# A change to a kernel

A Trainium2 kernel in raw Bass for eight cores. Each change is traced through the code before it is run; then its result is given, and at the end why.

## The inputs

From the reference program:

~~~python
kernel_name = 'mk_prb_d1_jaxref_4096_1995b4'
~~~

The reference program's inputs, by name, type and shape, before any split over the cores:

~~~text
L0_attn_x: float32 [1, 8192, 4096]
L0_attn_Wq: float32 [4096, 4096]
L0_attn_bq: float32 [4096]
L0_attn_Wk: float32 [4096, 4096]
L0_attn_bk: float32 [4096]
L0_attn_Wv: float32 [4096, 4096]
L0_attn_bv: float32 [4096]
L0_attn_bias_weight: float32 [16, 3]
L0_ffn_weight: float32 [4096, 4096]
~~~

## The kernel

This version passes the check below. Parts that the changes do not touch are left out, as marked.

~~~python
import contextlib
import math
import numpy as np
import ml_dtypes
import concourse.bass as bass
import concourse.mybir as mybir
F32 = mybir.dt.float32
BF16 = mybir.dt.bfloat16
A = mybir.AluOpType
AX = mybir.AxisListType.X
ACT = mybir.ActivationFunctionType
BF = ml_dtypes.bfloat16
L = 8192
DM = 4096
FS = 512
HD = 256
NM = 16
KCH = 32
NG = 8
NS = 16
MCN = 64
EPS = 1e-5
MAGIC = 12582912.0
KB = 1024
LA = 2
WSLOT = 12
TM = 3
# ... lines 28 to 57 left out
def build():
# ... lines 59 to 66 left out
    d_wf = nc.dram_tensor("wf", [DM, DM], F32, kind="ExternalInput").ap()
# ... lines 68 to 79 left out
    d_rows = nc.dram_tensor("rows_scr", [3, L], F32, kind="Internal").ap()
# ... lines 81 to 84 left out
    def at(name, shape, dtype, off):
        end = off + int(np.prod(shape[1:])) * mybir.dt.size(dtype)
        assert end <= ARENA_PP, (name, end)
        return nc.alloc_sbuf_tensor_at(name, shape, dtype, offset=base + off)
    RA, RB, RC, RD, RE, RF = (0, 32 * KB, 64 * KB + 256, 96 * KB + 256, 128 * KB + 256, 160 * KB + 256)
    RG = RF + 32 * KB
    wkT = at("wkT", [128, KCH, FS], BF16, RA)
    wqT = at("wqT", [128, KCH, FS], BF16, RB)
    wvT = at("wvT", [128, KCH, FS], BF16, RC)
    K_res = at("Kres", [128, 2, L], BF16, RA)
    V_res = at("Vres", [128, MCN, HD + 2], BF16, RB)
    wiT = at("wiT", [128, KCH, FS], BF16, RC)
    xn = [at(f"xn{i}", [128, KCH, 512], BF16, (RD, RE)[i]) for i in range(2)]
    xi = [at(f"xi{i}", [128, KCH, 512], BF16, (RD, RE)[i]) for i in range(2)]
    wqb = [at(f"wqb{i}", [128, 4, 512], BF16, RE + 4 * KB * i) for i in range(8)]
    wkl = [at(f"wkl{i}", [128, 2048], F32, (RE if i < 4 else RB - 32 * KB) + 8 * KB * i) for i in range(8)]
    ring = [at(f"ring{i}", [128, 2048], F32, RF + 8 * KB * i) for i in range(4)]
    ringb = [at(f"ringb{i}", [128, 2048], BF16, RF + 8 * KB * i) for i in range(4)]
    first = [at(f"first{i}", [128, 2048], F32, RC + 8 * KB * i) for i in range(4)]
    firstb = [at(f"firstb{i}", [128, 2048], BF16, RC + 8 * KB * i) for i in range(4)]
    stg = at("stg", [128, 2048], BF16, RG)
# ... lines 106 to 113 stand in the diff
    xs = [at(f"xs{i}", [128, HD], F32, RE + KB * i) for i in range(4)]
    yt = [at(f"yt{i}", [128, FS], F32, RF + 16 * KB + 2 * KB * i) for i in range(4)]
    _pk = [RG + 8 * KB + 256]
    def sb(n, s, d):
        off = _pk[0]
        t = at(n, s, d, off)
        _pk[0] = off + ((int(np.prod(s[1:])) * mybir.dt.size(d) + 31) // 32) * 32
        return t
    bv_bc = sb("bv_bc", [128, FS], F32)
    wfp = sb("wfp", [128, 64], F32)
    ones_f = sb("ones_f", [128, 128], F32)
    wft = sb("wft", [128, 1], F32)
    s_wcol = sb("s_wcol", [128, 1], F32)
    r_wcol = sb("r_wcol", [128, 1], F32)
    rec = sb("rec", [128, 4], F32)
# ... lines 129 to 134 stand in the diff
    sx_all = sb("sx_all", [128, 64], F32)
    rmul = sb("rmul", [128, 64], F32)
    ones_b = sb("ones_b", [128, 128], BF16)
    c_T = sb("c_T", [128, 256], BF16)
    bkT = sb("bkT", [128, 4], F32)
    bqT = sb("bqT", [128, 4], F32)
    bqTb = sb("bqTb", [128, 4], BF16)
    bqe = sb("bqe", [128, 4], F32)
    c_eps = sb("c_eps", [128, 1], F32)
    nmx = sb("nmx", [128, 4, NM], F32)
    nqk = sb("nqk", [128, 2], F32)
    nsr = sb("nsr", [128, 2], F32)
    eb = sb("eb", [128, 1], F32)
    st_bn = sb("st_bn", [128, 48], F32)
    st_mv = sb("st_mv", [128, 8, 2], F32)
# ... lines 150 to 155 stand in the diff
    c_bwT = at("c_bwT", [3, 2], F32, RA + 30 * KB + 768)
    c_A = at("c_A", [2, 64], F32, RA + 31 * KB)
    c_Abf = at("c_Abf", [2, 64], BF16, RA + 31 * KB + 256)
    es = contextlib.ExitStack()
# ... lines 160 to 166 stand in the diff
    s_bqm, s_bqe = sem("BQM"), sem("BQE")
    s_ld = [sem(f"LD{i}") for i in range(4)]
    s_vself, s_aself, s_pself = sem("VSELF"), sem("ASELF"), sem("PSELF")
# ... lines 170 to 178 left out
    s_mean, s_rs = sem("MEANS"), sem("RSTDS")
    s_rowm, s_rowr, s_rowf = sem("MEANROW"), sem("RSTDROW"), sem("RMULROW")
    s_bcm, s_bcr, s_bc2 = sem("MEANBC"), sem("RSTDBC"), sem("FFNBC")
    s_xc, s_sc, s_rm = sem("CENTRED"), sem("SCALED"), sem("RMUL")
    s_fold = sem("FOLD")
# ... lines 184 to 190 stand in the diff
    s_one = sem("VONES")
    s_q2 = [sem(f"Q2LD{i}") for i in range(2)]
    s_sr, s_ex, s_pv, s_ac, s_ae = sem("SCORE"), sem("EXP"), sem("PV"), sem("ACCDONE"), sem("ACCEV")
# ... lines 194 to 206 left out
    tiles = [("tm", 0, g) for g in range(4)]
    tiles += [("wq", 0, g) for g in range(4)]
    tiles += [("wv", 0, g) for g in range(8)]
    tiles += [("tm", m, g) for m in range(1, TM + 1) for g in range(8)]
    def units_of(m):
        if m < 4:
            return range(16 + 5 * (m - 2), 21 + 5 * (m - 2))
        return range(26 + 4 * (m - 4), min(30 + 4 * (m - 4), 4 * NM))
    plan = {}
    for m in range(2, NM):
# ... lines 217 to 226 stand in the diff
    def ring_free(t):
        if t[0] == "tm":
            u = 4 * t[1] + t[2] // 2
            if t[1] >= TM:
                return (s_rg, ranged(u)) if early_range(t[1], t[2] // 2) else (s_bs, 2 * u + t[2] % 2 + 1)
            return (s_xnt[1], u + 1) if t[2] % 2 else (s_tg, 8 * u + 8)
        if t[0] == "fm":
            return s_xc, 8 * (t[1] - TM) + t[2] + 1
# ... lines 235 to 237 left out
    def landed(t):
        if t[0] == "tm" and t[1] == 0 and t[2] >= 4:
# ... lines 240 to 244 left out
    def tm_tile(m, g):
        if m == 0 and g >= 4:
            return first[g - 4], firstb[g - 4]
        n = pos["tm", m, g]
        return ring[n % 4], ringb[n % 4]
# ... lines 250 to 271 stand in the diff
    def ring2_free(t):
        if t[0] == "xi":
            return s_xit, 8 * t[1] + t[2] + 1
        return s_t2, others.index(t) + 1
    flat3 = [("xi", lt, g) for lt in range(1, NS) for g in range(8)]
    pos3 = {t: n for n, t in enumerate(flat3)}
# ... lines 278 to 283 stand in the diff
        return (s_ac, 4 * (s + 1)) if mc == MCN - 1 else (s_pv, 63 * s + mc + 1)
    def tile_src(t):
        kind, m, g = t
        if kind == "fm":
# ... lines 288 to 290 left out
        if kind == "tm":
            r = (4 * m + g // 2) * 128
            return d_x[r:r + 128, (g % 2) * 2048:(g % 2 + 1) * 2048]
        if kind == "wf":
# ... lines 295 to 303 left out
    def sync_prog(e):
        for g in range(4):
            load(e, ("tm", 0, g))
        for g in range(4, 8):
            e.dma_start(out=first[g - 4][:], in_=tile_src(("tm", 0, g))).then_inc(s_tf[g - 4], 16)
# ... lines 309 to 314 left out
        for t in tiles[pos["tm", 1, 0]:]:
# ... lines 316 to 324 left out
        def q_load(s):
            h, lt = divmod(s, NS)
            e.dma_start(out=q2[s % 2][:], in_=d_qscr[h * HD:(h + 1) * HD, lt * 512:(lt + 1) * 512].rearrange(
                "(a p) t -> p a t", p=128)).then_inc(s_q2[s % 2], 16)
        e.wait_ge(s_xc, 8 * (NM - TM))
        e.wait_ge(s_bs, 8 * NM)
# ... lines 331 to 335 left out
        q_load(0)
# ... lines 337 to 340 left out
        for c in range(7):
            v_chunk(0, c)
        for sl in range(4):
# ... lines 344 to 358 stand in the diff
                            e.wait_ge(s_yst[lc], 16 * s)
                        else:
                            e.wait_ge(s_pg, 12 * NM)
                        e.dma_start(out=xs[lc][:], in_=d_xsl[r:r + 128, 0:HD]).then_inc(s_xs[lc], 16)
        for c in range(8):
            i = 15 * MCN + 8 * c + 7
            e.wait_ge(s_sr, i + 1)
# ... lines 366 to 382 left out
        for s in range(NS, 2 * NS):
            lt = s - NS
            e.wait_ge(s_sr, MCN * s)
            if s + 1 < 2 * NS:
                q_load(s + 1)
            for lc in range(4):
                if lt + 1 < NS:
# ... lines 390 to 392 left out
        for lc in range(4):
            e.wait_ge(s_out[lc], 16 * NS)
    def vector_prog(e):
        nv = [0]
        def then_self(inst):
            nv[0] += 1
            inst.then_inc(s_vself, 1)
        def wait_self():
            e.wait_ge(s_vself, nv[0])
        e.memset(c_eps[:], EPS)
        e.memset(ones_b[:], 1.0)
        e.memset(c_T[:], 0.0).then_inc(s_ini, 1)
        def bilinear():
            e.wait_ge(s_cst, 16 * 7)
            e.wait_ge(s_amm, 1)
            then_self(e.tensor_mul(out=c_A[:], in0=pb[7][0:2, 0:64], in1=c_rc[:]))
            wait_self()
            then_self(e.tensor_add(out=c_A[:], in0=c_A[:], in1=c_dc[:]))
            then_self(e.tensor_copy(out=bqTb[:], in_=bqT[:]))
            wait_self()
            e.tensor_copy(out=c_Abf[:], in_=c_A[:]).then_inc(s_abf, 1)
        def range_half(src, g, last):
            then_self(e.reduce_max(out=mx2[:, g % 2, g // 2:g // 2 + 1], in_=src, axis=AX))
            e.tensor_reduce(out=mn2[:, g % 2, g // 2:g // 2 + 1], in_=src, axis=AX, op=A.min).then_inc(last, 1)
        def moments(m, lc):
            u = 4 * m + lc
            if u:
                e.wait_ge(s_mv, u)
            for h in range(2):
                e.wait_ge(*landed(("tm", m, 2 * lc + h)))
                src = tm_tile(m, 2 * lc + h)[0]
                for i in range(4):
                    j = h * 4 + i
                    inst = e.bn_stats(out=st_bn[:, j * 6:j * 6 + 6], in_=src[:, i * 512:(i + 1) * 512])
                    if i < 3:
                        then_self(inst)
                    else:
                        inst.then_inc(s_bs, 1)
            wait_self()
            e.wait_ge(s_bs, 2 * u + 2)
            if u >= 8:
                e.wait_ge(s_sd, u - 7)
            e.bn_aggr(out=st_mv[:, u % 8, :], in_=st_bn[:]).then_inc(s_mv, 1)
        def means(m, lc):
            u = 4 * m + lc
            e.wait_ge(s_mv, u + 1)
            e.tensor_copy(out=stat[:, m, 1, lc:lc + 1], in_=st_mv[:, u % 8, 0:1]).then_inc(s_mean, 1)
        def rstds(m, lc):
            u = 4 * m + lc
            e.wait_ge(s_sd, u + 1)
            e.reciprocal(out=stat[:, m, 0, lc:lc + 1], in_=st_sd[:, u % 8:u % 8 + 1]).then_inc(s_rs, 1)
        def spread(m, lc):
            if not early_range(m, lc):
                return
            for h in range(2):
                src = tm_tile(m, 2 * lc + h)[0][:]
                then_self(e.reduce_max(out=mx2[:, h, lc:lc + 1], in_=src, axis=AX))
                inst = e.tensor_reduce(out=mn2[:, h, lc:lc + 1], in_=src, axis=AX, op=A.min)
                if h == 0:
                    then_self(inst)
                else:
                    inst.then_inc(s_rg, 1)
            wait_self()
            e.wait_ge(s_rg, ranged(4 * m + lc))
            then_self(e.tensor_max(out=stat[:, m, 2, lc:lc + 1], in0=mx2[:, 0, lc:lc + 1], in1=mx2[:, 1, lc:lc + 1]))
            then_self(e.tensor_tensor(out=stat[:, m, 3, lc:lc + 1], in0=mn2[:, 0, lc:lc + 1],
                                      in1=mn2[:, 1, lc:lc + 1], op=A.min))
        def normed_tokens(m, lc):
            u = 4 * m + lc
            means(m, lc)
            rstds(m, lc)
            e.wait_ge(s_mean, u + 1)
            e.wait_ge(s_rs, u + 1)
            halves = tm_tile(m, 2 * lc), tm_tile(m, 2 * lc + 1)
            for h in range(2):
                if u:
                    e.wait_ge(s_tg, 8 * u - 4 + 4 * h)
                if h:
                    e.wait_ge(s_xnt[0], u + 1)
# ... lines 472 to 482 stand in the diff
        def centre(m, g):
            t = ring[pos["fm", m, g] % 4]
            p, part = g % 2, g // 2
            e.wait_ge(*landed(("fm", m, g)))
            if g == 0:
                e.wait_ge(s_bcm, 16 * (m - TM + 1))
                e.wait_ge(s_pg, 12 * (m - 1))
            e.tensor_tensor(out=xn[m % 2][:, 8 * part:8 * part + 8, 256 * p:256 * p + 256],
                            in0=chunks(t, 256), in1=bc[:, 1:2, 256 * p:256 * p + 256].broadcast_to([128, 8, 256]),
                            op=A.subtract).then_inc(s_xc, 1)
        def scale(m, r):
            n = 12 * m + r
            if r == 0:
# ... lines 496 to 501 stand in the diff
            spread(u // 4, u % 4)
        for lc in range(4):
            moments(0, lc)
            normed_tokens(0, lc)
# ... lines 506 to 511 left out
        def fold_evict(k):
            e.wait_ge(s_fold, k + 1)
# ... lines 514 to 573 stand in the diff
        e.reduce_max(out=nqk[:, 1:2], in_=nmx[:, 2:4, :].rearrange("p a b -> p (a b)"), axis=AX).then_inc(s_nq, 1)
        e.wait_ge(s_nsq, 1)
        then_self(e.tensor_mul(out=eb[:], in0=nsr[:, 0:1], in1=nsr[:, 1:2]))
# ... lines 577 to 579 left out
        def normalise(s):
            h, lt = divmod(s, NS)
            for lc in range(4):
                e.wait_ge(s_ae, 4 * s + lc + 1)
                then_self(e.reciprocal(out=rec[:, lc:lc + 1], in_=accs[:, lc, HD:HD + 1]))
            for lc in range(4):
# ... lines 586 to 589 left out
                e.scalar_tensor_tensor(out=dst, in0=accs[:, lc, 0:HD], scalar=rec[:, lc:lc + 1], in1=dst,
                                       op0=A.mult, op1=A.add).then_inc(s_nrm, 1)
        def stats2_end(s):
            wait_self()
# ... lines 594 to 600 stand in the diff
            then_self(e.tensor_sub(out=tmpa[:], in0=hi, in1=mean))
            then_self(e.tensor_sub(out=tmpb[:], in0=mean, in1=lo))
            wait_self()
            then_self(e.tensor_max(out=tmpa[:], in0=tmpa[:], in1=tmpb[:]))
            wait_self()
            then_self(e.tensor_mul(out=tmpa[:], in0=tmpa[:], in1=rstd))
            wait_self()
            then_self(e.tensor_scalar(out=sx_all[:, cols], in0=tmpa[:], scalar1=1.0 / 127.0, scalar2=1e-8,
                                      op0=A.mult, op1=A.max))
            wait_self()
# ... lines 611 to 616 stand in the diff
        def weight_scale():
            e.wait_ge(s_wfm, 1)
            then_self(e.tensor_scalar_mul(out=s_wcol[:], in0=pb[7][:, 0:1], scalar1=1.0 / (DM * DM)))
            wait_self()
            then_self(e.tensor_scalar_add(out=r_wcol[:], in0=s_wcol[:], scalar1=1e-8))
            wait_self()
            then_self(e.reciprocal(out=r_wcol[:], in_=r_wcol[:]))
            wait_self()
        def wi_group(t, g):
            then_self(e.tensor_scalar(out=t, in0=t, scalar1=r_wcol[:], scalar2=1.0,
                                      op0=A.mult, op1=A.min))
            wait_self()
            then_self(e.tensor_scalar(out=t, in0=t, scalar1=-1.0, scalar2=MAGIC, op0=A.max, op1=A.add))
            wait_self()
            e.tensor_scalar(out=wiT[:, 4 * g:4 * g + 4, :], in0=t, scalar1=MAGIC, scalar2=None,
                            op0=A.subtract).then_inc(s_t2, 1)
        def xi_tile(t, lt, g):
# ... lines 634 to 641 left out
            if lt == 1 and g == 0:
                for c in range(4):
                    e.wait_ge(s_yst[c], 16 * NS)
            if lt >= 2:
                e.wait_ge(s_ff, 4 * (lt - 2) + 2 * p + 2)
            e.tensor_scalar(out=xi[lt % 2][:, 8 * part:8 * part + 8, cols], in0=x_, scalar1=MAGIC, scalar2=MAGIC,
                            op0=A.add, op1=A.subtract).then_inc(s_xit, 1)
        for s in range(NS):
            if s == WSLOT:
                weight_scale()
            for k, t in enumerate(tiles2[s]):
                n = pos2[t]
                src = ring[n % 3][:]
                e.wait_ge(s_l2[n % 3], 16 * (n // 3 + 1))
                if t[0] == "tm":
                    range_half(src, t[2], s_t2)
                elif t[0] == "wf":
                    e.tensor_reduce(out=wfp[:, t[2]:t[2] + 1], in_=src, axis=AX, op=A.add,
                                    apply_absolute_value=True).then_inc(s_t2, 1)
                elif t[0] == "wi":
# ... lines 662 to 672 stand in the diff
        then_self(e.tensor_scalar_mul(out=sx_all[:], in0=sx_all[:], scalar1=s_wcol[:]))
        wait_self()
# ... lines 675 to 678 left out
        def ffn_out(lt, lc):
# ... lines 680 to 682 left out
            e.scalar_tensor_tensor(out=yt[lc][:], in0=pb[7][:], scalar=sx_all[:, n:n + 1], in1=yt[lc][:],
                                   op0=A.mult, op1=A.add).then_inc(s_y, 1)
        for lt in range(NS):
            normalise(NS + lt - 1)
            for lc in range(4):
                if lt + 1 < NS:
# ... lines 689 to 692 left out
    def scalar_prog(e):
        def std(m, lc):
            u = 4 * m + lc
            e.wait_ge(s_mv, u + 1)
            if u >= 8:
                e.wait_ge(s_rs, u - 7)
            e.activation(out=st_sd[:, u % 8:u % 8 + 1], in_=st_mv[:, u % 8, 1:2], func=ACT.Sqrt, bias=c_eps[:]).then_inc(s_sd, 1)
        def evict(m, r):
            n = 12 * m + r
            sl = n % 4
            if m >= TM and r < 8:
                e.wait_ge(s_sc, 8 * (m - TM) + r + 1)
            else:
                e.wait_ge(s_pg, n + 1)
            if m >= TM and r == 8:
                e.wait_ge(s_rs, 4 * m + 4)
            if n >= 4:
                e.wait_ge(s_ob[sl], 16 * (n // 4))
            src = pb[n % 6][:]
            if r < 8:
# ... lines 713 to 721 stand in the diff
                e.activation(out=ob[sl][:], in_=src, func=ACT.Copy,
                             scale=stat[:, m, 0, r - 8:r - 7]).then_inc(s_ev, 1)
            e.wait_ge(s_ev, n + 1)
            if r < 8:
                scr = d_kscr if r < 4 else d_qscr
                dst = scr[(r % 4) * 128:(r % 4 + 1) * 128, m * 512:(m + 1) * 512]
            else:
                dst = d_vscr[m * 512 + (r - 8) * 128:m * 512 + (r - 7) * 128, :]
            e.dma_start(out=dst, in_=ob[sl][:]).then_inc(s_ob[sl], 16)
        def wk_cast(g):
# ... lines 732 to 734 left out
            e.copy(out=wkT[:, 4 * g:4 * g + 4, :], in_=chunks(wkl[g], 512)).then_inc(s_wkc, 1)
        def tr_evict(m, lc):
            for q in range(8):
                t = 8 * (4 * m + lc) + q
                e.wait_ge(s_tg, t + 1)
                e.copy(out=xn[m % 2][:, 4 * q:4 * q + 4, lc * 128:(lc + 1) * 128],
                       in_=pb[tr_bank(m, t)][:].rearrange("p (a b) -> p a b", b=128)).then_inc(s_te, 1)
        for lc in range(4):
            std(0, lc)
            tr_evict(0, lc)
        for g in range(8):
            wk_cast(g)
        for r in range(4):
# ... lines 748 to 768 stand in the diff
        std(2, 1)
        for r in range(4):
            evict(1, r)
        for lc in range(4):
            tr_evict(2, lc)
            evict(1, 4 + 2 * lc)
# ... lines 775 to 790 stand in the diff
                e.wait_ge(s_ac, 4 * s + lc + 1)
                if s:
# ... lines 793 to 795 left out
                e.copy(out=accs[:, lc, :], in_=pb[lc][:, 0:HD + 1]).then_inc(s_ae, 1)
        for i in range(2 * NS * MCN):
            s, mc = divmod(i, MCN)
            e.wait_ge(s_sr, i + 1)
            if i >= 4:
                e.wait_ge(*pv_done(i - 4))
            e.activation(out=expS[i % 4][:], in_=pb[s_bank[i % 3]][:], func=ACT.Exp, bias=eb[:]).then_inc(s_ex, 1)
            if mc == 1 and s:
                acc_evict(s - 1)
        acc_evict(2 * NS - 1)
    def tensor_prog(e):
        e.wait_ge(s_cst, 16 * 7)
        e.matmul(pb[7][0:2, 0:64], c_bwT[:], c_bivf[:], start=True, stop=True).then_inc(s_amm, 1)
        def bias_mm():
            e.wait_ge(s_tdma, 16 * 32)
            e.wait_ge(s_abf, 1)
            for j in range(4):
                inst = e.matmul(pb[7][:, j:j + 1], c_T[:, (j // 2) * 128:(j // 2 + 1) * 128], bqTb[:, j:j + 1],
                                start=True, stop=True)
            inst.then_inc(s_bqm, 1)
        def bank_free(n):
            if n >= 6:
                e.wait_ge(s_ev, n - 5)
                k = n - 6
                m, r = divmod(k, 12)
                if r < 8:
                    e.wait_ge(s_sq, 8 * m + r + 1)
        def proj_group(m, r, w, k):
# ... lines 824 to 831 left out
            return e.matmul(pb[n % 6][:], lhs, rhs, start=(k == 0), stop=(k == KCH - 1))
        def streamed(m, r0, w, ready):
            for r in range(r0, r0 + 4):
                bank_free(12 * m + r)
            for g in range(8):
                ready(g)
                for k in range(4 * g, 4 * g + 4):
                    for r in range(r0, r0 + 4):
                        inst = proj_group(m, r, w, k)
                        if k == KCH - 1:
                            inst.then_inc(s_pg, 1)
        def transpose_group(m, t):
# ... lines 844 to 846 left out
                e.wait_ge(s_xnt[h], u + 1)
            prior = t - len(t_bank[m])
# ... lines 849 to 856 stand in the diff
                f = 4 * (q % 4) + j
                inst = e.matmul(pb[tr_bank(m, t)][:, j * 128:(j + 1) * 128], src[:, f * 128:(f + 1) * 128], c_id[:],
                                start=(j == 0), stop=(j == 3))
            inst.then_inc(s_tg, 1)
        def transpose_unit(m, lc):
            for q in range(8):
                transpose_group(m, 8 * (4 * m + lc) + q)
        def by_group(m, r, w):
            bank_free(12 * m + r)
            for k in range(KCH):
                if m == 1 and r % 2 == 0 and k % 4 == 0:
                    transpose_group(2, 8 * (8 + r // 2 - 2) + k // 4)
                if m >= TM and r == 0 and k % 8 == 0:
                    e.wait_ge(s_xc, 8 * (m - TM) + 2 * (k // 8) + 2)
                inst = proj_group(m, r, w, k)
# ... lines 872 to 885 stand in the diff
                k = 4 * g + kk
                if k >= 4:
                    e.wait_ge(s_fev[k % 2], (k - 4) // 2 + 1)
                if k == 1:
                    e.wait_ge(s_bqe, 1)
                if k == 2:
                    e.wait_ge(s_ev, 3)
                    e.wait_ge(s_sq, 3)
                if k == 3:
                    e.wait_ge(s_ev, 4)
                    e.wait_ge(s_sq, 4)
                for oc in range(4):
                    inst = e.matmul(pb[f_bank[k % 4]][:, oc * 128:(oc + 1) * 128],
# ... lines 899 to 901 left out
                inst.then_inc(s_fold, 1)
        def tokens_ready(m):
            e.wait_ge(s_te, 32 * (m + 1))
        def k_halves(m):
# ... lines 906 to 912 stand in the diff
                for r in range(4):
                    for k in range(KCH):
                        inst = e.matmul(pb[(12 * m + r) % 6][:, cols], wkT[:, k, r * 128:(r + 1) * 128],
                                        xn[m % 2][:, k, cols], start=(hf == 0 and k == 0),
                                        stop=(hf == 1 and k == KCH - 1))
                    if hf == 1:
                        inst.then_inc(s_pg, 1)
        def k_ready0(g):
            e.wait_ge(s_wkc, g + 1)
        def q_ready0(g):
            if g + 2 < 8:
                fold(g + 2)
            for i in range(2):
# ... lines 926 to 933 stand in the diff
                    transpose_unit(0, lc)
                tokens_ready(0)
# ... lines 936 to 939 left out
                streamed(0, 4, wqT, q_ready0)
                norm_mm(0, 0)
                norm_mm(0, 1)
                streamed(0, 8, wvT, v_ready0)
            else:
                if m == 1:
                    k_halves(1)
                elif m == 2:
# ... lines 948 to 956 stand in the diff
                e.wait_ge(s_q2[s % 2], 16 * (s // 2 + 1))
            if s in (0, NS) and mc % 8 == 0:
                e.wait_ge(s_kc[mc // 8], 16 * (s // NS + 1))
            if i == 0:
                e.wait_ge(s_nr, 4 * NM)
            if i == 1:
                e.wait_ge(s_ev, 12 * NM)
            if i >= 3:
                e.wait_ge(s_ex, i - 2)
            for d in range(2):
                inst = e.matmul(pb[s_bank[i % 3]][:], K_res[:, d, mc * 128:(mc + 1) * 128], q2[s % 2][:, d, :],
                                start=(d == 0), stop=(d == 1))
            inst.then_inc(s_sr, 1)
        def pv(i):
            s, mc = divmod(i, MCN)
# ... lines 972 to 974 left out
            if s in (0, NS) and mc % 8 == 0:
                e.wait_ge(s_vc[mc // 8], 16 * (s // NS + 1))
            for lc in range(4):
                if mc == 0 and s:
                    e.wait_ge(s_ae, 4 * (s - 1) + lc + 1)
                inst = e.matmul(pb[lc][:, 0:HD + 1], expS[i % 4][:, lc * 128:(lc + 1) * 128], V_res[:, mc, 0:HD + 1],
                                start=(mc == 0), stop=(mc == MCN - 1))
                if mc == MCN - 1:
                    inst.then_inc(s_ac, 1)
            if mc < MCN - 1:
                inst.then_inc(s_pv, 1)
        def ffn(lt, lc):
# ... lines 987 to 992 left out
            for k in range(KCH):
                inst = e.matmul(pb[7][:], xi[lt % 2][:, k, lc * 128:(lc + 1) * 128], wiT[:, k, :],
                                start=(k == 0), stop=(k == KCH - 1))
            inst.then_inc(s_ff, 1)
# ... lines 997 to 999 left out
        for i in range(NI):
            s, mc = divmod(i, MCN)
            if i == WSLOT * MCN:
                e.wait_ge(s_wfs, 1)
                e.matmul(pb[7][:, 0:1], ones_f[:], wft[:], start=True, stop=True).then_inc(s_wfm, 1)
            if s >= NS and mc % 16 == 0:
                ffn(s - NS, mc // 16)
# ... lines 1007 to 1009 left out
    def gpsimd_prog(e):
        for dst, src in ((c_bwT, d_bwT), (c_bivf, d_bivf), (c_rc, d_rc), (c_dc, d_dc), (bkT, d_bk), (bqT, d_bq),
                         (c_id, d_id)):
            e.dma_start(out=dst[:], in_=src).then_inc(s_cst, 16)
        e.wait_ge(*landed(("tm", 0, 5)))
# ... lines 1015 to 1018 left out
        for g in range(4, 8):
            e.wait_ge(*((s_xnt[1], g // 2 + 1) if g % 2 else (s_tg, 8 * (g // 2) + 8)))
# ... lines 1021 to 1050 stand in the diff
        e.dma_start(out=bv_bc[:], in_=d_bv[0:1, :].partition_broadcast(128)).then_inc(s_bvl, 16)
        e.wait_ge(s_bvl, 16)
        def y0_store(s):
            for lc in range(4):
# ... lines 1055 to 1063 stand in the diff
                        ).then_inc(s_bc2, 16)
        for s in range(NS):
            if s:
                y0_store(s - 1)
# ... lines 1068 to 1077 stand in the diff
            r = lt * 512 + lc * 128
            e.wait_ge(s_nrm, 64 + n + 1)
            e.dma_start(out=d_out[r:r + 128, :], in_=yt[lc][:]).then_inc(s_out[lc], 16)
        def y_bias(lt, lc):
            e.wait_ge(s_yl[lc], 32 * (lt + 1))
# ... lines 1083 to 1088 stand in the diff
            for lc in range(4):
                if lt:
                    out_store(lt - 1, lc)
            for lc in range(4):
                y_bias(lt, lc)
        for lc in range(4):
            out_store(NS - 1, lc)
# ... lines 1096 to 1102 left out
def make_in_maps(inputs, ncore=8):
# ... lines 1104 to 1112 left out
    wf = np.ascontiguousarray(np.asarray(inputs["L0_ffn_weight"], np.float32))
# ... lines 1114 to 1118 left out
    for c in range(ncore):
        sl = slice(FS * c, FS * (c + 1))
        m = dict(
# ... lines 1122 to 1128 left out
            wf=wf,
# ... lines 1130 to 1150 left out
~~~

## The check

Each version is built for the chip and then run in the instruction-level simulator with its race detector on. The run must end, and the outputs must be finite and agree with the reference within bounds. A version can fail by a data race, a semaphore race, a deadlock, NaN or inf, wrong values, a read of memory that it has not written, or a refusal by the build. The simulator fills memory that was never written with NaN and refuses most reads of bytes that still belong to an earlier tile.

## Change 1, to the kernel above

~~~diff
--- before.py
+++ after.py
@@ -106,8 +106,7 @@
     bc = at("bc", [128, 2, 512], F32, RG)
     c_id = at("c_id", [128, 128], BF16, RB + 32 * KB)
     ob = [at(f"ob{i}", [128, 512], BF16, RG + 4 * KB + KB * i) for i in range(4)]
-    sq = [at(f"sq{i}", [128, 512], BF16, RG + 8 * KB + KB * i) for i in range(2)]
-    sqs = [at(f"sqs{i}", [128, 512], BF16, RG + 10 * KB + KB * i) for i in range(2)]
+    sq = [at(f"sq{i}", [128, 512], BF16, RG + 8 * KB + KB * i) for i in range(4)]
     expS = [at(f"expS{i}", [128, 512], BF16, RF + 24 * KB + KB * i) for i in range(4)]
     q2 = [at(f"q2{i}", [128, 2, 512], BF16, RF + 28 * KB + 2 * KB * i) for i in range(2)]
     accs = at("accs", [128, 4, HD + 1], F32, RG + 4 * KB)
@@ -129,6 +128,7 @@
     tmpa = sb("tmpa", [128, 4], F32)
     tmpb = sb("tmpb", [128, 4], F32)
     tmpr = sb("tmpr", [128, 4], F32)
+    frow = [sb(f"frow{i}", [128, 32], F32) for i in range(4)]
     assert _pk[0] <= RG + 12 * KB
     _pk[0] = RG + 12 * KB
     stat = sb("stat", [128, NM, 4, 4], F32)
@@ -150,6 +150,7 @@
     st_sd = sb("st_sd", [128, 8], F32)
     mx2 = sb("mx2", [128, 2, 4], F32)
     mn2 = sb("mn2", [128, 2, 4], F32)
+    prow = sb("prow", [128, 32], F32)
     c_bivf = at("c_bivf", [3, 64], F32, RA + 30 * KB)
     c_rc = at("c_rc", [2, 64], F32, RA + 30 * KB + 256)
     c_dc = at("c_dc", [2, 64], F32, RA + 30 * KB + 512)
@@ -160,7 +161,7 @@
     pb = [es.enter_context(nc.psum_tensor(f"pb{i}", [128, 512], F32)) for i in range(8)]
     s_bank = (6, 4, 5)
     f_bank = (6, 7, 2, 3)
-    t_bank = ((4, 5, 6), (4, 5, 6, 7), (6,))
+    t_bank = ((4, 5, 6), (0, 1), (6,))
     def sem(name):
         return es.enter_context(nc.semaphore(name))
     s_cst, s_abf, s_amm, s_tdma, s_ini = sem("CST"), sem("ABF"), sem("AMM"), sem("TDMA"), sem("INI")
@@ -184,7 +185,8 @@
     s_fev = [sem(f"FOLDEV{i}") for i in range(2)]
     s_pg, s_ev = sem("PROJGROUP"), sem("PROJEV")
     s_ob = [sem(f"OBSTORE{i}") for i in range(4)]
-    s_sq, s_sqs, s_nm, s_nr = sem("SQUARE"), sem("SQSUM"), sem("NORMMM"), sem("NORMRED")
+    s_sq, s_nm, s_nr = sem("SQUARE"), sem("NORMMM"), sem("NORMRED")
+    s_pr, s_fr = sem("PROJROWS"), sem("FFNROWS")
     s_nq, s_nsq, s_eb = sem("NORMMAX"), sem("NORMSQRT"), sem("EXPBIAS")
     s_kc = [sem(f"KCHUNK{i}") for i in range(8)]
     s_vc = [sem(f"VCHUNK{i}") for i in range(8)]
@@ -217,10 +219,9 @@
         tm = [("tm", u // 4, 2 * (u % 4) + h) for u in units_of(m) for h in range(2)] if m < NM - 2 else []
         fm = [("fm", m + 1, g) for g in range(8)] if m + 1 < NM else []
         if m == 2:
-            order = tm[:8] + [t for p in zip(fm, tm[8:]) for t in p] + fm[len(tm) - 8:]
+            order = tm[:4] + [t for p in zip(fm, tm[4:6]) for t in p] + fm[2:] + tm[6:]
         else:
-            n = min(len(tm), 8)
-            order = [t for p in zip(fm, tm) for t in p] + tm[n:] + fm[n:]
+            order = [t for p in zip(fm, tm[:4]) for t in p] + fm[len(tm[:4]):] + tm[4:]
         plan[m] = order
         tiles += order
     pos = {t: n for n, t in enumerate(tiles)}
@@ -250,22 +251,25 @@
     def wq_tile(g):
         return first[g - 4] if g >= 4 else ring[pos["wq", 0, g] % 4]
     def early_range(m, lc):
-        return m >= 7 and lc < 2
+        return m >= 6 and lc >= 2
     def ranged(u):
         return sum(early_range(v // 4, v % 4) for v in range(u + 1))
+    late = [u for u in range(4 * NM) if not early_range(u // 4, u % 4)]
     tiles2, nwf = [], 0
     for s in range(NS):
-        per = [("tm", s, g) for g in range(8) if not early_range(s, g // 2)]
-        for k in range(3 if s < 7 else 9):
-            if nwf < 64:
-                per.insert(2 * k + 1, ("wf", 0, nwf))
-                nwf += 1
+        n = 3 if s < WSLOT else 2
+        per = [("tm", u // 4, 2 * (u % 4) + h) for u in late[:n] for h in range(2)]
+        late = late[n:]
+        for k in range(min(6, 64 - nwf)):
+            per.insert(2 * k + 1, ("wf", 0, nwf))
+            nwf += 1
         if s == WSLOT:
             per += [("wi", 0, g) for g in range(8)]
         if s > WSLOT:
             per += [("xi", 0, g) for g in range(8) if g // 4 == s - WSLOT - 1]
         tiles2.append(per)
-    assert nwf == 64
+    assert nwf == 64 and not late
+    last_late = {m: max(g for per in tiles2 for k, m_, g in per if k == "tm" and m_ == m) for m in range(NM)}
     flat2 = [t for per in tiles2 for t in per]
     pos2 = {t: n for n, t in enumerate(flat2)}
     others = [t for t in flat2 if t[0] != "xi"]
@@ -278,6 +282,8 @@
     def norm_bank(m, j):
         return 7 if m == 1 else 6 + j % 2
     def tr_bank(m, t):
+        if m == 1 and t >= 48:
+            return 4 + t % 2
         return t_bank[m][t % len(t_bank[m])]
     def pv_done(i):
         s, mc = divmod(i, MCN)
@@ -344,15 +350,16 @@
             e.wait_ge(s_ob[sl], 16 * (3 * 16))
         v_chunk(0, 7)
         for s in range(NS):
-            if s >= 1:
-                e.wait_ge(s_sr, MCN * s)
-            q_load(s + 1)
             for k, t in enumerate(tiles2[s]):
+                if k == 2:
+                    if s >= 1:
+                        e.wait_ge(s_sr, MCN * s)
+                    q_load(s + 1)
                 n = pos2[t]
                 if n >= 3:
                     e.wait_ge(*ring2_free(flat2[n - 3]))
                 e.dma_start(out=ring[n % 3][:], in_=tile_src(t)).then_inc(s_l2[n % 3], 16)
-                if k == 1:
+                if k == 5 or k == len(tiles2[s]) - 1 < 5:
                     for lc in range(4):
                         r = s * 512 + lc * 128
                         if s >= 1:
@@ -472,11 +479,6 @@
                 e.tensor_scalar(out=halves[0][1][:] if h else stg[:], in0=halves[h][0][:],
                                 scalar1=stat[:, m, 1, lc:lc + 1], scalar2=stat[:, m, 0, lc:lc + 1],
                                 op0=A.subtract, op1=A.mult).then_inc(s_xnt[h], 1)
-        def norm_sum(m, j):
-            e.wait_ge(s_sq, 8 * m + 2 * j + 2)
-            if 4 * m + j >= 2:
-                e.wait_ge(s_nm, 4 * m + j - 1)
-            e.tensor_tensor(out=sqs[j % 2][:], in0=sq[0][:], in1=sq[1][:], op=A.add).then_inc(s_sqs, 1)
         def norm_max(m, j):
             e.wait_ge(s_nm, 4 * m + j + 1)
             e.reduce_max(out=nmx[:, j, m:m + 1], in_=pb[norm_bank(m, j)][:], axis=AX).then_inc(s_nr, 1)
@@ -496,6 +498,13 @@
                 e.wait_ge(s_bcr, 16 * (m - TM + 1))
             e.wait_ge(s_pg, n + 1)
             e.tensor_tensor(out=pb[n % 6][:], in0=pb[n % 6][:], in1=bc[:, 0, :], op=A.mult).then_inc(s_sc, 1)
+        def proj_rows(m):
+            e.wait_ge(s_mean, min(4 * (m + 2) + 4, 4 * NM))
+            if m > 1:
+                e.wait_ge(s_rs, 4 * (m + 1) + 4)
+                e.wait_ge(s_rowr if m > 2 else s_rowm, 64 * (m - 2) if m > 2 else 64)
+            lo = min(m + 1, NM - 2)
+            e.transpose(out=prow[:], in_=stat[:, lo:lo + 2, :, :].rearrange("p a b c -> p (a b c)")).then_inc(s_pr, 1)
         def unit_stats(u):
             moments(u // 4, u % 4)
             means(u // 4, u % 4)
@@ -514,60 +523,49 @@
             e.tensor_copy(out=wqT[:, k, :], in_=pb[f_bank[k % 4]][:]).then_inc(s_fev[1], 1)
         for g in range(2):
             wq_cast(g)
-        norm_sum(0, 0)
-        norm_sum(0, 1)
         wq_cast(2)
         for g in range(8):
             if g + 3 < 8:
                 wq_cast(g + 3)
             for k in range(4 * g + 1, 4 * g + 4, 2):
                 fold_evict(k)
-        for j in range(2, 4):
-            norm_sum(0, j)
-            norm_max(0, j - 2)
-        for j in range(2, 4):
+        for j in range(2):
             norm_max(0, j)
         for lc in range(4):
             moments(1, lc)
             normed_tokens(1, lc)
-        moments(2, 0)
-        normed_tokens(2, 0)
-        moments(2, 1)
-        norm_sum(1, 0)
-        norm_sum(1, 1)
-        normed_tokens(2, 1)
-        moments(2, 2)
-        normed_tokens(2, 2)
-        norm_max(1, 0)
-        norm_sum(1, 2)
-        moments(2, 3)
-        normed_tokens(2, 3)
-        norm_max(1, 1)
-        norm_sum(1, 3)
+            if lc == 1:
+                norm_max(0, 2)
+                norm_max(0, 3)
+        for lc in range(4):
+            moments(2, lc)
+            if lc > 1:
+                norm_max(1, lc - 2)
+            normed_tokens(2, lc)
+        norm_max(1, 2)
         for lc in range(4):
             unit_stats(4 * TM + lc)
-        norm_max(1, 2)
+        proj_rows(1)
         norm_max(1, 3)
         for m in range(2, NM):
-            for u in range(4 * TM, 4 * TM + 4) if m == 2 else units_of(m - 1) if m < NM - 1 else ():
-                rstds(u // 4, u % 4)
             todo = plan[m]
-            for r in range(8):
-                for t in todo[r * len(todo) // 8:(r + 1) * len(todo) // 8]:
+            for r in range(12):
+                for t in todo[r * len(todo) // 12:(r + 1) * len(todo) // 12]:
                     if t[0] == "fm":
                         centre(t[1], t[2])
                     elif t[2] % 2:
                         unit_stats(4 * t[1] + t[2] // 2)
-                if m >= TM:
+                if m >= TM and r < 8:
                     scale(m, r)
-                if m >= TM and r in (1, 2):
-                    norm_max(m - 1, r + 1)
-                if r in (3, 5, 7):
-                    norm_sum(m, r // 2 - 1)
-            norm_max(m, 0)
-            norm_sum(m, 3)
-            norm_max(m, 1)
-        norm_max(NM - 1, 2)
+                if r == 1 and m > 2:
+                    norm_max(m - 1, 3)
+                if r == 6:
+                    for u in range(4 * TM, 4 * TM + 4) if m == 2 else units_of(m - 1) if m < NM - 1 else ():
+                        rstds(u // 4, u % 4)
+                    if m + 1 < NM:
+                        proj_rows(m)
+                if r in (6, 8, 10):
+                    norm_max(m, r // 2 - 3)
         norm_max(NM - 1, 3)
         e.wait_ge(s_nr, 4 * NM)
         then_self(e.reduce_max(out=nqk[:, 0:1], in_=nmx[:, 0:2, :].rearrange("p a b -> p (a b)"), axis=AX))
@@ -594,7 +592,7 @@
             mean, rstd = stat[:, s, 1, :], stat[:, s, 0, :]
             hi, lo = stat[:, s, 2, :], stat[:, s, 3, :]
             cols = slice(4 * s, 4 * s + 4)
-            late = slice(2, 4) if early_range(s, 0) else slice(0, 4)
+            late = slice(0, 2) if early_range(s, 3) else slice(0, 4)
             then_self(e.tensor_max(out=hi[:, late], in0=mx2[:, 0, late], in1=mx2[:, 1, late]))
             then_self(e.tensor_tensor(out=lo[:, late], in0=mn2[:, 0, late], in1=mn2[:, 1, late], op=A.min))
             wait_self()
@@ -611,6 +609,14 @@
             then_self(e.reciprocal(out=tmpr[:], in_=sx_all[:, cols]))
             wait_self()
             e.tensor_mul(out=rmul[:, cols], in0=tmpr[:], in1=rstd).then_inc(s_rm, 1)
+        def ffn_row_tiles(half):
+            e.wait_ge(s_rm, 8 * half + 8)
+            mean = nmx[:].rearrange("p a b -> p (a b)")[:, 32 * half:32 * half + 32]
+            then_self(e.tensor_copy(out=mean.rearrange("p (a b) -> p a b", b=4),
+                                    in_=stat[:, 8 * half:8 * half + 8, 1, :]))
+            wait_self()
+            e.transpose(out=frow[2 * half][:], in_=mean).then_inc(s_fr, 1)
+            e.transpose(out=frow[2 * half + 1][:], in_=rmul[:, 32 * half:32 * half + 32]).then_inc(s_fr, 1)
         def weight_mean():
             e.wait_ge(*ring2_free(("wf", 0, 63)))
             e.reduce_sum(out=wft[:], in_=wfp[:], axis=AX).then_inc(s_wfs, 1)
@@ -662,11 +668,13 @@
                     wi_group(chunks(ring[n % 3], 512), t[2])
                 else:
                     xi_tile(ring[n % 3], 0, t[2])
-                if k == 0 and s:
+                if k == 2 and s:
                     normalise(s - 1)
-                if t == ("tm", s, 7):
+                if t[0] == "tm" and t[2] == last_late[t[1]]:
                     e.wait_ge(*ring2_free(t))
-                    stats2_end(s)
+                    stats2_end(t[1])
+                    if t[1] in (7, 15):
+                        ffn_row_tiles(t[1] // 8)
                 if t == ("wf", 0, 63):
                     weight_mean()
         wait_self()
@@ -713,9 +721,9 @@
                 b = (bkT if r < 4 else bqe)[:, r % 4:r % 4 + 1]
                 e.activation(out=ob[sl][:], in_=src, func=ACT.Identity, bias=b).then_inc(s_ev, 1)
                 k = 8 * m + r
-                if k >= 2:
-                    e.wait_ge(s_sqs, k // 2)
-                e.activation(out=sq[r % 2][:], in_=src, func=ACT.Square, bias=b).then_inc(s_sq, 1)
+                if k >= 4:
+                    e.wait_ge(s_nm, k // 2 - 1)
+                e.activation(out=sq[r % 4][:], in_=src, func=ACT.Square, bias=b).then_inc(s_sq, 1)
             elif m < TM:
                 e.copy(out=ob[sl][:], in_=src).then_inc(s_ev, 1)
             else:
@@ -748,21 +756,26 @@
             evict(0, r)
         e.wait_ge(s_bqm, 1)
         e.copy(out=bqe[:], in_=pb[7][:, 0:4]).then_inc(s_bqe, 1)
-        for k in range(0, 32, 2):
-            e.wait_ge(s_fold, k + 1)
-            e.copy(out=wqT[:, k, :], in_=pb[f_bank[k % 4]][:]).then_inc(s_fev[0], 1)
-        e.wait_ge(s_bqe, 1)
-        for g in range(8):
+        def wv_cast(g):
             e.wait_ge(*landed(("wv", 0, g)))
             if g == 0:
                 e.wait_ge(s_wqc, 8)
             e.copy(out=wvT[:, 4 * g:4 * g + 4, :], in_=chunks(ring[pos["wv", 0, g] % 4], 512)).then_inc(s_wvc, 1)
-            if g == 3:
-                for r in range(4, 8):
-                    evict(0, r)
+        for k in range(0, 32, 2):
+            e.wait_ge(s_fold, k + 1)
+            e.copy(out=wqT[:, k, :], in_=pb[f_bank[k % 4]][:]).then_inc(s_fev[0], 1)
+            if k >= 18 and k % 4 == 2:
+                wv_cast((k - 18) // 4)
+        e.wait_ge(s_bqe, 1)
+        for r in range(4, 8):
+            evict(0, r)
+            wv_cast(r)
+        for lc in range(2):
+            std(1, lc)
+            tr_evict(1, lc)
         for r in range(8, 12):
             evict(0, r)
-        for lc in range(4):
+        for lc in range(2, 4):
             std(1, lc)
             tr_evict(1, lc)
         std(2, 0)
@@ -775,16 +788,16 @@
             if lc in (0, 1):
                 std(2, 2 + lc)
             evict(1, 5 + 2 * lc)
-        for u in range(4 * TM, 4 * TM + 4):
-            std(u // 4, u % 4)
         for m in range(2, NM):
+            prior = range(4 * TM, 4 * TM + 4) if m == 2 else list(units_of(m - 1))[2:] if m < NM - 1 else ()
+            now = list(units_of(m))[:2] if m < NM - 2 else ()
             for r in range(12):
                 if r == 11 and m == NM - 1:
                     e.wait_ge(s_nq, 1)
                     e.activation(out=nsr[:], in_=nqk[:], func=ACT.Sqrt).then_inc(s_nsq, 1)
                 evict(m, r)
-            for u in units_of(m) if m < NM - 2 else ():
-                std(u // 4, u % 4)
+                for u in prior if r == 3 else now[:1] if r == 5 else now[1:] if r == 8 else ():
+                    std(u // 4, u % 4)
         e.wait_ge(s_eb, 1)
         def acc_evict(s):
             for lc in range(4):
@@ -849,8 +862,11 @@
             if prior >= 0:
                 e.wait_ge(s_te, prior + 1)
             if t == 32:
-                e.wait_ge(s_ev, 12)
-            if t in (34, 35, 64):
+                e.wait_ge(s_ev, 8)
+                e.wait_ge(s_sq, 8)
+            if t in (48, 49):
+                e.wait_ge(s_ev, 11 + t - 48)
+            if t == 64:
                 e.wait_ge(s_nr, 4)
             src = tm_tile(m, 2 * (u % 4))[1] if h else stg
             for j in range(4):
@@ -872,14 +888,17 @@
             inst.then_inc(s_pg, 1)
         def norm_mm(m, j):
             q = 4 * m + j
-            e.wait_ge(s_sqs, q + 1)
+            e.wait_ge(s_sq, 2 * q + 2)
             if q >= 2:
                 e.wait_ge(s_nr, q - 1)
             if m == 1:
                 e.wait_ge(s_nr, q)
             if q == 8:
                 e.wait_ge(s_te, 96)
-            e.matmul(pb[norm_bank(m, j)][:], ones_b[:], sqs[j % 2][:], start=True, stop=True).then_inc(s_nm, 1)
+            for i in range(2):
+                inst = e.matmul(pb[norm_bank(m, j)][:], ones_b[:], sq[(2 * j + i) % 4][:], start=(i == 0),
+                                stop=(i == 1))
+            inst.then_inc(s_nm, 1)
         def fold(g):
             e.wait_ge(s_wqc, g + 1)
             for kk in range(4):
@@ -906,7 +925,7 @@
             for r in range(4):
                 bank_free(12 * m + r)
             for hf in range(2):
-                for lc in range(2 * hf, 2 * hf + 2):
+                for lc in range(2 * hf, 4 * hf):
                     transpose_unit(m, lc)
                 e.wait_ge(s_te, 32 * m + 16 * hf + 16)
                 cols = slice(hf * 256, (hf + 1) * 256)
@@ -926,8 +945,10 @@
                 e.wait_ge(s_fev[i], 2 * (g + 1))
         def v_ready0(g):
             e.wait_ge(s_wvc, g + 1)
-            if g >= 6:
-                norm_mm(0, g - 4)
+            if g in (4, 6):
+                norm_mm(0, g // 2)
+            if g in (5, 7):
+                transpose_unit(1, g // 2 - 2)
         for m in range(NM):
             if m == 0:
                 for lc in range(4):
@@ -948,9 +969,8 @@
                     tokens_ready(2)
                 for r in range(4 if m == 1 else 0, 12):
                     by_group(m, r, (wkT, wqT, wvT)[r // 4])
-                    if r in (6, 8, 10):
-                        norm_mm(m, r // 2 - 3)
-                norm_mm(m, 3)
+                    if r in (4, 6, 8, 10):
+                        norm_mm(m, r // 2 - 2)
         def qk(i):
             s, mc = divmod(i, MCN)
             if mc == 0:
@@ -1021,30 +1041,29 @@
             e.dma_start(out=first[g - 4][:], in_=tile_src(("wq", 0, g))).then_inc(s_wql[g], 16)
         for g in range(8):
             load(e, ("wv", 0, g))
-        rows = d_rows.rearrange("k (m c p) -> k m p c", c=4, p=128)
-        def row_store(k, m, ready, done):
-            e.wait_ge(ready, 4 * m + 4)
-            e.dma_start(out=rows[k, m], in_=stat[:, m, k, :], allow_slow_non_contiguous=True).then_inc(done, 16)
+        def row_store(k, m, col, done):
+            for b in range(4):
+                e.dma_start(out=d_rows[k, m * 512:(m + 1) * 512].rearrange("(c b i) -> b c i", b=4, i=32)[b],
+                            in_=prow[32 * b + col:32 * b + col + 4, :]).then_inc(done, 16)
         def row_load(k, m, done, landed_at, there):
             e.wait_ge(done, landed_at)
             e.dma_start(out=bc[:, k, :], in_=d_rows[k, m * 512:(m + 1) * 512].rearrange(
                 "(a b) -> a b", a=1).partition_broadcast(128)).then_inc(there, 16)
-        for m in range(TM + 1):
-            row_store(1, m, s_mean, s_rowm)
+        e.wait_ge(s_pr, 1)
+        row_store(1, TM, 20, s_rowm)
         e.wait_ge(s_tg, 32 * TM)
-        row_load(1, TM, s_rowm, 16 * (TM + 1), s_bcm)
-        for m in range(2, NM):
-            if m + 1 < NM:
-                row_store(0, m + 1, s_rs, s_rowr)
-            if m + 2 < NM:
-                row_store(1, m + 2, s_mean, s_rowm)
-            if m + 1 < NM:
-                if m >= TM:
-                    e.wait_ge(s_sc, 8 * (m - TM) + 8)
-                row_load(0, m + 1, s_rowr, 16 * (m + 2 - TM), s_bcr)
-            if m + 2 < NM:
+        row_load(1, TM, s_rowm, 64, s_bcm)
+        for m in range(2, NM - 1):
+            e.wait_ge(s_pr, m)
+            row_store(0, m + 1, 0 if m < NM - 2 else 16, s_rowr)
+            if m < NM - 2:
+                row_store(1, m + 2, 20, s_rowm)
+            if m >= TM:
+                e.wait_ge(s_sc, 8 * (m - TM) + 8)
+            row_load(0, m + 1, s_rowr, 64 * (m - 1), s_bcr)
+            if m < NM - 2:
                 e.wait_ge(s_xc, 8 * (m + 1 - TM) + 8)
-                row_load(1, m + 2, s_rowm, 16 * (m + 3), s_bcm)
+                row_load(1, m + 2, s_rowm, 64 * m, s_bcm)
         e.wait_ge(s_pg, 12 * 15 + 8)
         e.memset(V_res[:, :, HD:HD + 2], 1.0).then_inc(s_one, 1)
         e.wait_ge(s_nr, 4 * NM)
@@ -1055,9 +1074,15 @@
                 r = s * 512 + lc * 128
                 e.wait_ge(s_nrm, 4 * s + lc + 1)
                 e.dma_start(out=d_y0[r:r + 128, :], in_=xs[lc][:]).then_inc(s_yst[lc], 16)
+        def ffn_row_store(half):
+            e.wait_ge(s_fr, 2 * half + 2)
+            for k in range(2):
+                for b in range(4):
+                    e.dma_start(out=d_rows[1 + k, 4096 * half:4096 * half + 4096].rearrange(
+                        "(x b i) -> b x i", b=4, i=32)[b],
+                                in_=frow[2 * half + k][32 * b:32 * b + 32, :]).then_inc(s_rowf, 16)
         def ffn_rows(lt):
-            e.wait_ge(s_rowm, 16 * NM)
-            e.wait_ge(s_rowf, 16 * (NS if lt else 1))
+            e.wait_ge(s_rowf, 128 * (lt // 8 + 1))
             if lt:
                 e.wait_ge(s_xit, 8 * lt)
             e.dma_start(out=bc[:], in_=d_rows[1:3, lt * 512:(lt + 1) * 512].partition_broadcast(128)
@@ -1068,10 +1093,8 @@
             for lc in range(4):
                 e.wait_ge(s_xs[lc], 16 * (s + 1))
                 e.tensor_tensor(out=xs[lc][:], in0=xs[lc][:], in1=bv_bc[:, 0:HD], op=A.add).then_inc(s_xb, 1)
-            e.wait_ge(s_rm, s + 1)
-            e.dma_start(out=rows[2, s], in_=rmul[:, 4 * s:4 * s + 4],
-                        allow_slow_non_contiguous=True).then_inc(s_rowf, 16)
             if s == WSLOT:
+                ffn_row_store(0)
                 ffn_rows(0)
         def out_store(lt, lc):
             n = 4 * lt + lc
@@ -1083,6 +1106,7 @@
             e.tensor_tensor(out=yt[lc][:, HD:FS], in0=yt[lc][:, HD:FS], in1=bv_bc[:, HD:FS],
                             op=A.add).then_inc(s_yb, 1)
         y0_store(NS - 1)
+        ffn_row_store(1)
         for lt in range(NS):
             if lt + 1 < NS:
                 ffn_rows(lt + 1)
~~~

### Trace

1. The diff, hunk by hunk:
 - `sq` goes from 2 to 4 slots over the bytes of `sqs`, which is removed.
 - `frow` (4 x [128,32] fp32) and `prow` ([128,32] fp32) are new.
 - `t_bank[1]` becomes (0, 1). `tr_bank` gives 4 and 5 for m = 1, t >= 48.
 - `s_sqs` goes; `s_pr` and `s_fr` are new.
 - `plan`, `early_range`, `late`, `tiles2` and `last_late` are reordered or new.
 - The sync queue moves `q_load` and the `xs` load within each `tiles2[s]` loop.
 - Vector: `norm_sum` goes, `proj_rows` and `ffn_row_tiles` come, and the m loop runs r in 0..11 with `rstds` and `proj_rows` at r == 6.
 - Scalar: Square waits on `s_nm`; `wv_cast` and `std` are re-placed.
 - Tensor: transpose waits change, `norm_mm` becomes two accumulating matmuls, `k_halves` and `v_ready0` change.
 - GpSimd: row stores read `prow` and `frow`, with 64 or 128 per step.

2. Space. From RG+8 KB: 256 + bv_bc 2048 + wfp 256 + ones_f 512 + four 32-byte tiles 128 + tmpa/b/r 96 + frow 512 = 3808 bytes. This is under the 4096 that `assert _pk[0] <= RG + 12 * KB` permits. `sq` fills RG+8 KB to RG+12 KB, exactly the old `sq` plus `sqs`. The upper region grows by 128 bytes: its tiles come to 3296 bytes after RG+12 KB, ending at 212448 relative to `base`. ARENA_PP is on a left-out line.

3. `norm_mm`: `sq[(2 * j + i) % 4]` uses slots 0,1 for even j and 2,3 for odd j. Square k = 8m+r writes slot r%4 after `s_nm >= k//2 - 1`. At k = 4 that is 1, so pair 0 has been consumed; at k = 5 it is also 1; at k = 6 it is 2. The pair is one PSUM group, start on i = 0 and stop on i = 1, over one whole bank. The Trainium skill's PSUM page states that the first matmul clears the bits and the second accumulates, so the sum is the old one.

4. `prow` layout. Vector transposes 32x32 blocks, so prow[32b+c, i] = stat[32b+i, column c]. Columns are 16*(m-lo) + 4k + lc. `row_store(1, TM, 20)` after `proj_rows(1)` has lo = 2, so 16+4 = 20 is right. In the loop, lo = m+1: k=0 of m+1 is column 0 and k=1 of m+2 is column 20. At m = 14, lo = 14 and m+1 = 15 gives column 16, as written. Indexing is consistent.

5. Does the transpose read columns never written? `proj_rows(1)` takes all 32 columns of stat[:, 2:4], among them k = 2 and 3, which for m = 2, 3 are filled only by `stats2_end`, and k = 0 of m = 3. No printed line clears `stat` first. The bytes reach rows of `prow` that `row_store(1, TM, 20)` does not read (it stores only columns 20..23). This leaves a doubt about NaN in scratch, though no output is reached.

6. Is `prow` overwritten while the mean store still reads it? `proj_rows(m)` waits `s_rowr` 64*(m-2) only. However `centre(m+1, 0)`, earlier in iteration m, waits `s_bcm` 16*(m-1), and that load follows `s_rowm` 64*(m-1), which counts every mean store to date. For m = 2 the wait is on `s_rowm` 64 itself. Both reads are covered.

7. Can `proj_rows` be met at its position on the Vector queue? It begins `e.wait_ge(s_mean, min(4 * (m + 2) + 4, 4 * NM))`. `s_mean` is raised only by `means`, one per unit, on this same Vector queue. Values before the m loop: `normed_tokens` for m = 0, 1, 2 gives 12, and `unit_stats(4 * TM + lc)` gives 16. `proj_rows(1)` asks min(16, 64) = 16 and is met.

8. Iteration m = 2. `units_of(2)` = range(16, 21), so tm holds 10 tiles, and fm holds the 8 tiles of m = 3. The new order is `tm[:4] + [zip(fm, tm[4:6])] + fm[2:] + tm[6:]`:
 - indices 0..3: tm0..tm3
 - 4 fm0, 5 tm4, 6 fm1, 7 tm5
 - 8..13: fm2..fm7
 - 14..17: tm6..tm9
 
 `unit_stats` runs on each odd g: index 1 is unit 16, index 3 unit 17, index 7 unit 18, index 15 unit 19, index 17 unit 20.

9. The slices are `todo[r * 18 // 12:(r + 1) * 18 // 12]`. Starts for r = 0..7 are 0, 1, 3, 4, 6, 7, 9, 10. At the end of the r = 6 slice, indices 0..9 have been issued. Units 16, 17 and 18 are done, so `s_mean` is 19. Then `if r == 6` runs the `rstds` of units 12..15 and calls `proj_rows(2)`, which waits for min(4*4+4, 64) = 20.

10. Can anything else supply the twentieth increment? Unit 19 sits at index 15, in the r = 10 slice (15..15), behind this wait on the same in-order queue. No printed line on another engine raises `s_mean`, and `moments` waits `s_mv` equal to u, so units cannot be taken out of order by an unseen line. Vector therefore waits on itself.

11. Cross-check with m = 3: units 21..25, order fm0 tm0 fm1 tm1 fm2 tm2 fm3 tm3 fm4..7 tm4..9. Unit 23 sits at index 13, while r = 6 ends at index 9, so `s_mean` is 23 and 24 is asked. It stops in the same way. At m = 4 units 26 and 27 fall at indices 3 and 7 of 16, the slices through r = 6 reach index 8, and 28 is met. The mismatch belongs to the five-unit iterations.

12. Consequence. GpSimd stands at `e.wait_ge(s_pr, m)` with m = 2, so rows for m = 3 never load and `scale(3, 0)` is never reached. Scalar waits for `s_sc`, Tensor then for `s_ev`, and sync for ring slots.

13. Remaining places. Bank waits for t = 32, 33 (`s_ev` 8, `s_sq` 8) cover groups 6 and 7 in banks 0 and 1; t = 48, 49 wait `s_ev` 11 and 12, for groups 10 and 11 in banks 4 and 5. `ffn_row_tiles` waits `s_rm` 8 and 16, and `s_rowf` 128 per half matches 2 x 4 x 16.

14. Weighing. The unwritten columns in step 5 are read slightly earlier but flow to no stored row. The self-wait at `proj_rows(2)` holds on every schedule, since it depends only on program order and a count of 19 against 20. The forecast is a hang in iteration m = 2 on the Vector queue.

Verdict before the run: it deadlocks (chance of passing: 4 in 100).

### Result

The version read memory that it had not written, or went out of bounds.

~~~text
RuntimeError: Attempt to read data for sbuf tensor stat_125 (id: 89) accessed memory that's partially uninitialized
~~~

## Trying a fix

Step 5 named this fault: `proj_rows(1)` transposes all 32 columns of `stat[:, 2:4]`, and some were never written. The message's `stat_125` is that tensor, and `id: 89` its handle. An initial fill of `stat` supplies them; the self-wait of steps 9 to 11 is mended too.

~~~diff
--- before.py
+++ after.py
@@ -407,4 +407,5 @@
         def wait_self():
             e.wait_ge(s_vself, nv[0])
+        then_self(e.memset(stat[:].rearrange("p a b c -> p (a b c)"), 0.0))
         e.memset(c_eps[:], EPS)
         e.memset(ones_b[:], 1.0)
@@ -502,6 +503,7 @@
             e.wait_ge(s_mean, min(4 * (m + 2) + 4, 4 * NM))
             if m > 1:
-                e.wait_ge(s_rs, 4 * (m + 1) + 4)
+                e.wait_ge(s_rs, units_of(m - 1)[-1] + 1)
                 e.wait_ge(s_rowr if m > 2 else s_rowm, 64 * (m - 2) if m > 2 else 64)
+            wait_self()
             lo = min(m + 1, NM - 2)
             e.transpose(out=prow[:], in_=stat[:, lo:lo + 2, :, :].rearrange("p a b c -> p (a b c)")).then_inc(s_pr, 1)
@@ -563,6 +565,6 @@
                     for u in range(4 * TM, 4 * TM + 4) if m == 2 else units_of(m - 1) if m < NM - 1 else ():
                         rstds(u // 4, u % 4)
-                    if m + 1 < NM:
-                        proj_rows(m)
+                if r == 11 and m + 1 < NM:
+                    proj_rows(m)
                 if r in (6, 8, 10):
                     norm_max(m, r // 2 - 3)
~~~

The memset fills `stat`, and `wait_self` in `moments` orders it before the first mean. At r == 11 every unit of `plan[m]` is issued, so counts 20, 24 and, at m = 13, 64 are met. The wider `s_rs` wait and `wait_self` cover the other columns transposed. The row loads still precede the next `centre`. A second hidden fault, in phase two or on a left-out line, is the main risk. Chance of passing: 77 in 100.

The patched version passed the check.

The pass confirms the four edits together; none ran alone, and the patched version was not run on a chip. The memset satisfies the check and changes no stored row. Moving `proj_rows` to `r == 11` cures the self-wait, m = 13 included, and gives up the overlap of the row stores and loads with r = 7 to 11. The wider `s_rs` wait and the added `wait_self()` order other columns of the same transpose.

## Why change 1 failed

The deciding rule is the check's: the input of a Vector transpose may contain no unwritten byte, even if its result is unused. Before the change `row_store` read only the column group `stat[:, m, k, :]`, after its count, so the unwritten groups were never touched. The transposed block holds 20 such columns: k = 2 and 3 of m = 2, and k = 0, 2 and 3 of m = 3.

For this fault only the checker objects. The transpose moves values without mixing them, and the first `row_store` takes `prow` rows from column 20, the m = 3 means. Stale bytes would stay in scratch (not run on a chip).

The second fault, which no run showed, has its own rule: a wait on an in-order queue cannot be met by an increment that only the same queue issues later. `proj_rows` has to follow the last unit that it counts.

The trace in hindsight. Step 5 listed the unwritten columns correctly, then let them go with "though no output is reached". It assumed that a read matters only if its result is used, while the check as stated fails "a read of memory that it has not written". Step 14 repeated this, and ranked a later event first: `proj_rows(1)` precedes the m loop, so its read comes before any wait in `proj_rows(2)`.

The self-wait of steps 7 to 10 recounts correctly: 19 means issued, 20 asked. By the code it is a second real fault behind the first. No run showed it: the first stopped at the read, and the patched version calls `proj_rows` after the twentieth mean. Step 11's closing claim is too narrow. m = 13 has only units 62 and 63, in 12 tiles; unit 63 sits at index 7, while r = 6 ends at index 6, so 63 stands against 64 there too. Step 12 also misplaces the stops. The mean row of m = 3 is loaded before GpSimd's loop, and only its k = 0 row never loads. Tensor would stop already in iteration m = 2, at `norm_mm(2, 2)`: it waits for `s_nr` 9, which `norm_max(2, 0)` raises behind the self-wait. Scalar would then stop on `s_pg` in `evict(2, 9)`, before any wait on `s_sc`.

To carry over. When a narrow read is replaced by a whole-block operand such as a 32x32 transpose, check that every column of the block has a writer before the first call. In this simulator an unwritten column in the input of a Vector transpose fails even if its result is discarded.
